# A change to a kernel

A Trainium2 kernel in raw Bass. Each change is traced through the code before it is run; then its result is given, and at the end why.

## The inputs

From the reference program:

~~~python
kernel_name = 'mk_gnn_resnorm_d4_gnn_r8_16e9f8'
~~~

The reference program's inputs, by name, type and shape:

~~~text
x: float32 [6250, 256]
src: int32 [100000]
dst: int32 [100000]
edge_attr3_1x1: float32 [100000, 1, 1]
edge_weight: float32 [100000]
L0_gnn_W1: float32 [256, 256]
L0_gnn_att_src1: float32 [4, 64]
L0_gnn_att_dst1: float32 [4, 64]
L0_gnn_b1: float32 [256]
L0_gnn_W2: float32 [256, 256]
L0_gnn_att_src2: float32 [4, 64]
L0_gnn_att_dst2: float32 [4, 64]
L0_gnn_b2: float32 [256]
L1_gnn_W1_rel: float32 [256, 256]
L1_gnn_b1: float32 [256]
L1_gnn_W1_root: float32 [256, 256]
L1_gnn_W2_rel: float32 [256, 256]
L1_gnn_b2: float32 [256]
L1_gnn_W2_root: float32 [256, 256]
L1_gnn_W3_rel: float32 [256, 256]
L1_gnn_b3: float32 [256]
L1_gnn_W3_root: float32 [256, 256]
L2_gnn_w1: float32 [256, 256]
L2_gnn_gamma1: float32 [256]
L2_gnn_beta1: float32 [256]
L2_gnn_w2: float32 [256, 256]
L2_gnn_eps_weight: float32 [1]
L2_gnn_gamma_h: float32 [256]
L2_gnn_beta_h: float32 [256]
L3_gnn_W: float32 [256, 256]
L3_gnn_w_att_src: float32 [1, 4, 64]
L3_gnn_w_att_dst: float32 [1, 4, 64]
~~~

## The kernel

This version passes the check below. Parts that the changes do not touch are left out, as marked.

~~~python
from contextlib import ExitStack
import concourse.bass as bass
from concourse import mybir
P = 128
N = 6250
E = 100000
D = 256
H = 4
C = D // H
NT = -(-N // P)
NTP = NT + NT % 2
NP = NTP * P
# ... lines 13 to 32 left out
SU_STEPS = SU // 2 + 2
# ... lines 34 to 36 left out
SLOTW = D + 2 * H
MSGW = SLOTW
SUMW = D + 1
LEAD = 2
LOAD = 5
# ... lines 42 to 51 left out
EPS = 1e-5
# ... lines 53 to 61 left out
class Steps:
    def __init__(self, eng, sem):
        self.eng, self.sem, self.n = eng, sem, 0
    def __call__(self, ins):
        ins.then_inc(self.sem, 1)
        self.n += 1
        self.eng.wait_ge(self.sem, self.n)
# ... lines 69 to 74 left out
def pipeline(eng, *parts, slots=2):
    lags = [lag for _, lag in parts]
    peel = -(-(max(lags) + slots) // slots) * slots
    def step(n, r):
        for body, lag in parts:
            if not isinstance(n, int):
                body(n - lag if lag else n, (r - lag) % slots, False)
            elif 0 <= n - lag < NTP:
                body(n - lag, (n - lag) % slots, n - lag < slots)
    for n in range(peel):
        step(n, n % slots)
    with eng.Fori(peel // slots, NTP // slots) as i:
        for r in range(slots):
            step(i * slots + r, r)
    for n in range(NTP // slots * slots, NTP + max(lags)):
        step(n, n % slots)
def before(t, n):
    return isinstance(t, int) and t < n
# ... lines 93 to 96 left out
class Mem:
    def __init__(self, nc, ctx, phase):
        self.nc, self.ctx, self.phase, self.sems = nc, ctx, phase, []
    def sb(self, name, shape, dt=F32):
        return self.ctx.enter_context(self.nc.sbuf_tensor(f"{self.phase}_{name}", shape, dt))
    def ps(self, name, shape, dt=F32):
        return self.ctx.enter_context(self.nc.psum_tensor(f"{self.phase}_{name}", shape, dt))
    def sem(self, name):
        if not self.sems:
            self.ctx.callback(self.clear)
        self.sems.append(self.nc.alloc_semaphore(f"{self.phase}_{name}"))
        return self.sems[-1]
# ... lines 109 to 117 left out
        after = m.sb("after", [P, SC], I32)
# ... lines 119 to 126 left out
        dst_made, src_made, stored, dv = (m.sem(n) for n in ("dst_made", "src_made", "stored", "dve"))
# ... lines 128 to 216 left out
        dv = m.sem(f"dve")
# ... lines 218 to 299 left out
        loaded = Mem(nc, ctx, f"{name}_sorted").sem("loaded")
# ... lines 301 to 312 left out
        cols_made, pads_made, stored = m.sem("cols_made"), m.sem("pads_made"), m.sem("stored")
# ... lines 314 to 345 left out
        self.step_no, self.reached, self.equal, self.equal_at, self.pair, self.at, self.inside = (
            m.sb(n, [P, widest]) for n in ("step_no", "reached", "equal", "equal_at", "pair", "at", "inside"))
        self.in_pair, self.here = m.sb("in_pair", [P, QUAD]), m.sb("here", [P, QUAD])
# ... lines 349 to 352 left out
        self.tile, self.tmp = m.sb("tile", [1, ASTEP]), m.sb("tmp", [1, ASTEP])
# ... lines 354 to 393 left out
        ins = pe.matmul(wide[n][:, 0:NS], k.ones[O, :], mask[O, 0:NS], start=True, stop=True)
# ... lines 395 to 399 left out
        rows = w.rows(q)
# ... lines 401 to 404 left out
        ins = pe.transpose(step_ps[0:rows, q, 5:6], s.pair[0:1, at_q], k.ident[0:1, 0:1])
    ins.then_inc(w.steps_out, 1)
    for n in range(2):
        ins = pe.matmul(wide[n][0:1, 0:NS], s.kind[O, n:n + 1], s.inside[O, 0:NS], start=True, stop=True)
# ... lines 409 to 415 left out
        rows = w.rows(q)
# ... lines 417 to 422 left out
def step_table_on_vector(dve, st, k, s, w, small, wide, step_ps, counted):
    NO, NS, W = w.table.points, w.steps, w.width
    NU, PER_GROUP = w.table.per_unit, w.per_group
    O, WHOLE, WIDE = slice(0, NO), slice(0, NS), slice(0, w.blocks * P + 1)
# ... lines 427 to 431 left out
    st(dve.tensor_scalar(s.rank_i[O], s.rank_i[O], 10, None, op0=ALU.arith_shift_right))
    st(dve.tensor_copy(rank[O, 0:1], s.rank_i[O]))
    st(dve.tensor_scalar(s.tied[O, O], k.iota[O, O], k.partition[O], None, op0=ALU.is_lt))
# ... lines 435 to 453 left out
    at, pair, inside = s.at, s.pair, s.inside
# ... lines 455 to 465 left out
    tile, tmp, tmp_i = s.tile[:, WHOLE], s.tmp[:, WHOLE], s.tmp_i[:, WHOLE]
    def to_whole(values, op, by):
        st(dve.tensor_copy(tmp_i, values))
        st(dve.tensor_scalar(tmp_i, tmp_i, by, None, op0=op))
# ... lines 470 to 474 left out
        rows = slice(0, w.rows(q))
# ... lines 476 to 493 left out
def step_local_on_vector(dve, st, s, w, turn_ps):
    W = w.width
    for q in range(w.blocks):
        rows = slice(0, w.rows(q))
        tile_of, virtual, part, begin, end, of_pair = (w.of_step[rows, q, n:n + 1] for n in range(6))
        base, plain, low, high = (w.limit[rows, q, n:n + 1] for n in range(4))
        st(dve.tensor_scalar(plain, virtual, -1.0, 1.0, op0=ALU.mult, op1=ALU.add))
        st(dve.tensor_tensor(part, part, virtual, ALU.mult))
        st(dve.scalar_tensor_tensor(base, tile_of, float(P), plain, op0=ALU.mult, op1=ALU.mult))
# ... lines 503 to 507 left out
        pair_dst, here = w.pair_dst[rows, q], s.here[rows, 0:W]
        st(dve.tensor_scalar(pair_dst, pair_dst, plain, base, op0=ALU.mult, op1=ALU.subtract))
        st(dve.tensor_scalar(here, s.in_pair[rows, 0:W], low, None, op0=ALU.is_ge))
        st(dve.scalar_tensor_tensor(here, s.in_pair[rows, 0:W], high, here, op0=ALU.is_lt, op1=ALU.mult))
        st(dve.scalar_tensor_tensor(pair_dst, pair_dst, 1.0, here, op0=ALU.add, op1=ALU.mult))
        dve.sem_inc(w.local_made, 1)
    for q in range(w.blocks):
        rows = w.rows(q)
        dve.wait_ge(w.turned, q + 1)
        turned = turn_ps[:, 0:w.chunks * P].rearrange("p (j s) -> p j s", j=w.chunks)
# ... lines 518 to 522 left out
    rows = flat[base:base + ELEM].rearrange("(c e) -> c e", e=P)
    return rows[0:ROWF * P].rearrange("(q p) e -> p q e", p=P), rows[ROWF * P:NROW]
def prelude_phase(nc, k, x, table_x, dst_flat, src_flat, weight_flat, src_dram, weight_dram, row_dram, same_dram,
# ... lines 526 to 532 left out
    WE = D + 2 * H
    XG, XGROUPS = 6, NTP // LOAD
# ... lines 535 to 563 left out
        place_t, has, at = (m.sb(n, [P, P]) for n in ("place_t", "has", "at_place"))
# ... lines 565 to 570 left out
        rows = m.sb("rows", [P, 2, NQ, P])
# ... lines 572 to 574 left out
        w_sb, att, prod = m.sb("w", [P, 2, WE]), m.sb("att", [P, 2, D]), m.sb("prod", [P, 2, D])
# ... lines 576 to 585 left out
        dv, counted, first_counted = m.sem("dve"), m.sem("counted"), m.sem("first_counted")
# ... lines 587 to 598 left out
        stored, part_stored, loaded = (m.sem(n) for n in ("stored", "part_stored", "loaded"))
        w_in, w_ready, started, x_cleared = (m.sem(n) for n in ("w_in", "w_ready", "started", "x_cleared"))
        x_in = [m.sem(f"x_in{n}") for n in range(XGROUPS)]
        h_stored = [m.sem(f"h_stored{n}") for n in range(4)]
        turned, xt_made, summed, h_made = (m.sem(n) for n in ("x_turned", "xt_made", "summed", "h_made"))
# ... lines 604 to 693 left out
            def start(t):
                pool.wait_ge(h_made, t + 1)
                pool.indirect_dma_start(
                    out=start_dram, out_offset=bass.IndirectOffsetOnAxis(ap=k.place[:, t:t + 1], axis=0),
                    in_=k.att[:, t * 2 * H + H:(t + 1) * 2 * H], in_offset=None).then_inc(started, 16)
# ... lines 699 to 722 left out
            def take(t):
                act.wait_ge(turned, t + 1)
                if t >= 2:
                    act.wait_ge(summed, t - 1)
                act.copy(xt[:, t % 2, :], xt_ps[t % 2][:, 0:D]).then_inc(xt_made, 1)
            def store(t):
                act.wait_ge(h_made, t + 1)
                act.dma_start(table_h[t * P:(t + 1) * P, :], h_out[:, t % 4, :]).then_inc(h_stored[t % 4], 16)
# ... lines 731 to 761 left out
            def multiply(t):
                pe.wait_ge(xt_made, t + 1)
                if t >= 2:
                    pe.wait_ge(h_made, t - 1)
                for c in range(2):
                    ins = pe.matmul(h_ps[t % 2][:, 0:WE], xt[:, t % 2, c * P:(c + 1) * P], w_sb[:, c, :],
                                    start=(c == 0), stop=(c == 1))
                ins.then_inc(summed, 1)
# ... lines 770 to 995 left out
        first = acc[0:NR, 2 * H * RL + RL:2 * H * RL + RL + SLOTW]
# ... lines 997 to 1135 left out
                def st(ins):
                    ins.then_inc(chain, 1)
                    done[0] += 1
                    dve.wait_ge(chain, su * CHAIN + done[0])
# ... lines 1140 to 1244 left out
def join_parts_phase(nc, k, name, acc):
    K2 = 2 * NCUT
    W = slice(0, K2)
    with ExitStack() as ctx:
# ... lines 1249 to 1263 left out
        dv, own_made, own_turned, group_made, group_turned = (
            m.sem(n) for n in ("dve", "own_made", "own_turned", "group_made", "group_turned"))
        less_made, weight_made, member_made, summed, added = (
            m.sem(n) for n in ("less_made", "weight_made", "member_made", "summed", "added"))
# ... lines 1268 to 1285 left out
        def _(dve):
# ... lines 1287 to 1314 left out
            for g in range(NCUT // 4):
# ... lines 1316 to 1318 left out
                for r in range(4):
# ... lines 1320 to 1323 left out
                    at = acc[:, bass.ds(tiles[r], MSGW)]
                    dve.tensor_tensor(at, at, sums[n % 4][:, 0:MSGW], ALU.add).then_inc(added, 1)
def sum_messages_phase(nc, k, name, table, acc, steps, src_dram, weight_dram, width, root=None):
    weighted = weight_dram is not None
    with ExitStack() as ctx:
# ... lines 1329 to 1344 left out
        if root is not None:
            w_root, bias, root_dram, row_stats = root
            w_sb = m.sb("w_root", [P, 2, D])
# ... lines 1348 to 1351 left out
            w_in, bias_in, acc_cleared, root_stored = (m.sem(n) for n in ("w_in", "bias_in", "acc_cleared", "root_stored"))
            loaded = [m.sem(f"loaded{s}") for s in range(2)]
# ... lines 1354 to 1402 left out
        def _(act):
            def weigh(i, s, chunks):
                g = i * ROUND + s
                act.wait_ge(gathered[s], i * (16 * U) + 16 * chunks)
                for j in range(chunks):
                    here = ring4[:, s, j, 0:D]
# ... lines 1409 to 1447 left out
        def _(dve):
# ... lines 1449 to 1452 left out
            def add(i, s):
# ... lines 1454 to 1458 left out
                for r in range(2):
                    dve.wait_ge(step_added, u * 2 + (r + 1))
                    at = acc[:, bass.ds(tiles[r], width)]
# ... lines 1462 to 1499 left out
        def _(pe):
            def sum_unit(i, s, first, between=None):
                u = i * 3 + s
                at = nc.values_load_multi_w_load_instructions(
                    steps.sums[0:1, bass.ds(u * 3, 3)], engines=(mybir.EngineType.PE,),
                    min_val=0, max_val=(ROUND * U - 4) * SUMW, skip_runtime_bounds_check_because="made so")[1]
                slots = at[0:2]
# ... lines 1507 to 1556 left out
def project_phase(nc, k, name, table_in, w, att_src, att_dst, bias, table_h, start_dram):
    WE = D + 2 * H
    with ExitStack() as ctx:
        m = Mem(nc, ctx, name)
        w_sb = m.sb("w", [P, 2, WE])
# ... lines 1562 to 1565 left out
        bias_sb = m.sb("bias", [P, WE])
# ... lines 1567 to 1569 left out
        w_in, dv = m.sem("w_in"), m.sem("dve")
        w_ready, started = m.sem("w_ready"), m.sem("started")
        loaded = [m.sem(f"loaded{n}") for n in range(NTP // LOAD)]
        stored = [m.sem(f"stored{s}") for s in range(4)]
        turned, xt_made, summed, h_made = m.sem("turned"), m.sem("xt_made"), m.sem("summed"), m.sem("h_made")
        block = ctx.enter_context(nc.Block())
        @block.sync
        def _(sp):
# ... lines 1578 to 1587 left out
            def store(t, s, first):
                sp.wait_ge(h_made, t + 1)
                sp.dma_start(table_h[bass.ds(t * P, P), :], h_out[:, s, :]).then_inc(stored[s], 16)
# ... lines 1591 to 1594 left out
        def _(pe):
# ... lines 1596 to 1604 left out
            def multiply(t):
                pe.wait_ge(xt_made, t + 1)
                if t >= 2:
                    pe.wait_ge(h_made, t - 1)
                for c in range(2):
                    ins = pe.matmul(h_ps[t % 2][:, 0:WE], xt[:, t % 2, c * P:(c + 1) * P], w_sb[:, c, :],
                                    start=(c == 0), stop=(c == 1))
                ins.then_inc(summed, 1)
# ... lines 1613 to 1618 left out
        def _(act):
            def take(t, s, first):
                act.wait_ge(turned, t + 1)
                if not first:
                    act.wait_ge(summed, t - 1)
                act.copy(xt[:, s, :], xt_ps[s][:, 0:D]).then_inc(xt_made, 1)
            pipeline(act, (take, 0))
        @block.vector
        def _(dve):
# ... lines 1628 to 1632 left out
            def take(t, s, first):
                dve.wait_ge(summed, t + 1)
                if not first:
                    dve.wait_ge(stored[s], (t - s) * 4)
                dve.tensor_copy(k.att[:, bass.ds(t * 2 * H, 2 * H)], h_ps[s % 2][:, D:WE])
                dve.tensor_tensor(h_out[:, s, :], h_ps[s % 2][:, 0:WE], bias_sb[:], ALU.add).then_inc(h_made, 1)
# ... lines 1639 to 1647 left out
SEG = 10
# ... lines 1649 to 1655 left out
def end_project_phase(nc, k, name, acc, table_h, end_bias, w, att_src, att_dst, bias, start_dram):
    WE = D + 2 * H
    BEHIND = SEG + 3
    with ExitStack() as ctx:
# ... lines 1660 to 1666 left out
        w_sb = m.sb("w", [P, 2, WE])
        att = m.sb("att", [P, 2, D])
        prod = m.sb("prod", [P, 2, D])
        bias_sb = m.sb("bias", [P, WE])
# ... lines 1671 to 1675 left out
        dv, w_in, numer_ready, numer_made, w_ready, started = (
# ... lines 1677 to 1679 left out
        stored = [m.sem(f"stored{s}") for s in range(4)]
        weights_made, h_scaled, seg_made = m.sem("weights_made"), m.sem("h_scaled"), m.sem("seg_made")
        turned, xt_made, summed, h_made = m.sem("turned"), m.sem("xt_made"), m.sem("summed"), m.sem("h_made")
        block = ctx.enter_context(nc.Block())
        acc3 = acc.rearrange("p (t w) -> p t w", w=MSGW)
        @block.sync
        def _(sp):
            def load(n):
                rows = table_h[n * SEG * P:(n + 1) * SEG * P, 0:D].rearrange("(t p) d -> p t d", p=P)
                sp.dma_start(h_in[:, n % 2], rows).then_inc(h_loaded[n % 2], 16)
            for n in range(2):
                load(n)
            for c in range(2):
                sp.dma_start(w_sb[:, c, 0:D], w[c * P:(c + 1) * P, :]).then_inc(w_in, 16)
            for n, a in enumerate((att_src, att_dst)):
                sp.dma_start(att[:, n, :], a.rearrange("h c -> (h c)").partition_broadcast(P)).then_inc(w_in, 16)
            sp.dma_start(bias_sb[:, 0:D], bias.partition_broadcast(P)).then_inc(w_in, 16)
# ... lines 1697 to 1707 left out
        def _(act):
            act.wait_ge(numer_ready, 1)
            act.activation(zn[:], zn[:], ACT.Exp)
            act.activation(mx[:], mx[:], ACT.Exp).then_inc(numer_made, 1)
            act.wait_ge(weights_made, 1)
            for i in range(NTP + BEHIND):
# ... lines 1714 to 1723 left out
                if t >= 0:
                    act.wait_ge(turned, t + 1)
                    if t >= 2:
                        act.wait_ge(summed, t - 1)
                    if t == 0:
                        act.wait_ge(end_bias_in, 32)
                    for c in range(2):
                        ins = act.activation(xt[:, t % 2, c * P:(c + 1) * P], xt_ps[t % 2][:, c * P:(c + 1) * P], ACT.Relu,
                                             bias=end_bias_sb[:, c:c + 1])
                    ins.then_inc(xt_made, 1)
        @block.tensor
        def _(pe):
            def turn(t):
# ... lines 1737 to 1740 left out
                for c in range(2):
                    at = t * MSGW + c * P
                    ins = pe.transpose(xt_ps[t % 2][:, c * P:(c + 1) * P], acc[:, at:at + P], k.ident[:])
                ins.then_inc(turned, 1)
            def multiply(t):
                pe.wait_ge(xt_made, t + 1)
                if t >= 4:
                    pe.wait_ge(h_made, t - 3)
                for c in range(2):
                    ins = pe.matmul(h_ps[t % 4][:, 0:WE], xt[:, t % 2, c * P:(c + 1) * P], w_sb[:, c, :],
                                    start=(c == 0), stop=(c == 1))
                ins.then_inc(summed, 1)
# ... lines 1753 to 1759 left out
        def _(dve):
# ... lines 1761 to 1765 left out
            dve.wait_ge(w_in, 80)
            weights_with_scores(dve, st, w_sb, att, prod)
            dve.sem_inc(w_ready, 1)
            for i in range(NTP + BEHIND):
                if i < NTP:
# ... lines 1771 to 1773 left out
                    if j == SEG - 1:
                        here = acc3[:, n * SEG:(n + 1) * SEG, 0:D]
                        st(ins)
                        dve.wait_ge(h_scaled, n + 1)
                        dve.tensor_tensor(here, here, h_in[:, n % 2], ALU.add).then_inc(seg_made, 1)
                t = i - BEHIND
                if t >= 0:
                    dve.wait_ge(summed, t + 1)
# ... lines 1782 to 1812 left out
def end_norm_phase(nc, k, name, acc, table_h, own, residual, table_out, out):
    with ExitStack() as ctx:
# ... lines 1815 to 1823 left out
        mean = m.sb("mean", [P, NTP])
        var = m.sb("var", [P, NTP])
        tmp = m.sb("tmp", [P, NTP])
        eps = m.sb("eps", [P, 1])
        dv, numer_ready, numer_made, weights_made = (
# ... lines 1829 to 1831 left out
        h_scaled, seg_made, var_made, root_made, norm_ready, normed, stored = (
            m.sem(n) for n in ("h_scaled", "seg_made", "var_made", "root_made", "norm_ready", "normed", "stored"))
        block = ctx.enter_context(nc.Block())
        acc3 = acc.rearrange("p (t w) -> p t w", w=MSGW)
# ... lines 1836 to 1839 left out
        def _(sp):
            for n, s, ts in segs:
                if n >= 2:
                    sp.wait_ge(seg_made, n - 1)
                if own:
                    sp.dma_start(h_in[:, s], rows(table_h, ts)[:, :, 0:D]).then_inc(h_loaded[s], 16)
                sp.dma_start(x_in[:, s], rows(residual, ts)).then_inc(x_loaded[s], 16)
            n_stored = 0
            for n, s, ts in segs:
                sp.wait_ge(normed, n + 1)
                stop = ts.stop if out is None else min(N // P, ts.stop)
                to = table_out if out is None else out
                sp.dma_start(to[ts.start * P:stop * P, :].rearrange("(t p) d -> p t d", p=P),
                             acc3[:, ts.start:stop, 0:D]).then_inc(stored, 16)
                n_stored += 16
                if stop < ts.stop:
                    sp.dma_start(out[stop * P:N, :], acc3[0:N % P, stop, 0:D]).then_inc(stored, 16)
# ... lines 1857 to 1859 left out
        def _(act):
# ... lines 1861 to 1871 left out
            def norm(n, ts):
                act.wait_ge(norm_ready, n + 1)
                for t in range(ts.start, ts.stop):
                    here = acc3[:, t, 0:D]
                    ins = act.activation(here, here, ACT.Identity, scale=var[:, t:t + 1], bias=mean[:, t:t + 1])
                ins.then_inc(normed, 1)
            if own:
                act.wait_ge(numer_ready, 1)
                act.activation(zn[:], zn[:], ACT.Exp)
                act.activation(mx[:], mx[:], ACT.Exp).then_inc(numer_made, 1)
            act.wait_ge(weights_made, 1)
            for n, s, ts in segs + [(len(segs), 0, None)]:
                if ts is not None:
                    scale_rows(n, s, ts)
                if n:
                    _, _, last = segs[n - 1]
                    act.wait_ge(var_made, n)
                    act.activation(var[:, last], var[:, last], ACT.Sqrt, bias=eps[:]).then_inc(root_made, 1)
# ... lines 1890 to 1893 left out
        def _(dve):
# ... lines 1895 to 1902 left out
            def finish(n, ts):
                dve.wait_ge(root_made, n + 1)
                st(dve.reciprocal(var[:, ts], var[:, ts]))
                st(dve.scalar_tensor_tensor(mean[:, ts], mean[:, ts], -1.0, var[:, ts], op0=ALU.mult, op1=ALU.mult))
                dve.sem_inc(norm_ready, 1)
            for n, s, ts in segs:
                here = acc3[:, ts, 0:D]
# ... lines 1910 to 1926 left out
                st(dve.tensor_tensor(tmp[:, ts], stats[:, ts, 1], stats[:, ts, 4], ALU.subtract))
                st(dve.tensor_tensor(tmp[:, ts], tmp[:, ts], tmp[:, ts], ALU.mult))
                st(dve.tensor_scalar(tmp[:, ts], tmp[:, ts], 0.25, None, op0=ALU.mult))
                st(dve.tensor_tensor(var[:, ts], stats[:, ts, 2], stats[:, ts, 5], ALU.add))
                st(dve.scalar_tensor_tensor(var[:, ts], var[:, ts], 1.0 / D, tmp[:, ts], op0=ALU.mult, op1=ALU.add))
                dve.sem_inc(var_made, 1)
                if n:
                    finish(n - 1, segs[n - 1][2])
            finish(len(segs) - 1, segs[-1][2])
def layernorm_phase(nc, k, name, acc, table_out, out, made_stats=None):
    with ExitStack() as ctx:
        m = Mem(nc, ctx, name)
        stats = made_stats or m.sb("stats", [P, NTP, 6])
        mean = m.sb("mean", [P, NTP])
        var = m.sb("var", [P, NTP])
        tmp = m.sb("tmp", [P, NTP])
        eps = m.sb("eps", [P, 1])
        dv, var_made, root_made = m.sem("dve"), m.sem("var_made"), m.sem("root_made")
        centred, normed, stored = m.sem("centred"), m.sem("normed"), m.sem("stored")
        block = ctx.enter_context(nc.Block())
        acc3 = acc.rearrange("p (t w) -> p t w", w=MSGW)
        segs = [(n, slice(n * SEG, (n + 1) * SEG)) for n in range(NTP // SEG)]
        @block.scalar
        def _(act):
            act.wait_ge(var_made, 1)
            act.activation(var[:], var[:], ACT.Sqrt, bias=eps[:]).then_inc(root_made, 1)
        @block.vector
        def _(dve):
            st = Steps(dve, dv)
            st(dve.memset(eps[:], EPS))
            if not made_stats:
                for t in range(NTP):
                    ins = dve.bn_stats(stats[:, t, :], acc3[:, t, 0:D])
                st(ins)
            st(dve.tensor_tensor(mean[:], stats[:, :, 1], stats[:, :, 4], ALU.add))
            st(dve.tensor_scalar(mean[:], mean[:], 0.5, None, op0=ALU.mult))
            st(dve.tensor_tensor(tmp[:], stats[:, :, 1], stats[:, :, 4], ALU.subtract))
            st(dve.tensor_tensor(tmp[:], tmp[:], tmp[:], ALU.mult))
            st(dve.tensor_scalar(tmp[:], tmp[:], 0.25, None, op0=ALU.mult))
            st(dve.tensor_tensor(var[:], stats[:, :, 2], stats[:, :, 5], ALU.add))
            st(dve.scalar_tensor_tensor(var[:], var[:], 1.0 / D, tmp[:], op0=ALU.mult, op1=ALU.add))
            dve.sem_inc(var_made, 1)
            dve.wait_ge(root_made, 1)
            st(dve.reciprocal(var[:], var[:]))
            for n, ts in segs:
                for t in range(ts.start, ts.stop):
                    ins = dve.tensor_scalar(acc3[:, t, 0:D], acc3[:, t, 0:D], mean[:, t:t + 1], var[:, t:t + 1],
                                            op0=ALU.subtract, op1=ALU.mult)
                ins.then_inc(normed, 1)
        @block.sync
        def _(sp):
            n_stored = 0
            for n, ts in segs:
                sp.wait_ge(normed, n + 1)
                if out is None:
                    parts = [(table_out, ts.stop)]
                else:
                    parts = [(out, min(N // P, ts.stop))]
                for table, stop in parts:
                    sp.dma_start(table[ts.start * P:stop * P, :].rearrange("(t p) d -> p t d", p=P),
                                 acc3[:, ts.start:stop, 0:D]).then_inc(stored, 16)
                    n_stored += 16
                if out is not None and stop < ts.stop:
                    sp.dma_start(out[stop * P:N, :], acc3[0:N % P, stop, 0:D]).then_inc(stored, 16)
# ... lines 1991 to 2105 stand in the diff
    with ExitStack() as ctx:
        m = Mem(nc, ctx, name)
        w_in_sb = m.sb("w_in_sb", [P, 2, 2, D])
        wT = m.sb("wT", [P, 2, 2, D])
        zT = m.sb("zT", [P, 2, NP])
        n_norm = m.sb("n_norm", [P, NP])
        xin = m.sb("xin", [P, 4, D])
        yin = m.sb("yin", [P, 2, D])
        yT = m.sb("yT", [P, 2, D])
        eps_w = m.sb("eps_w", [P, 1])
        cols = m.sb("cols", [P, 4, 2])
        tile_stats = m.sb("tile_stats", [P, 2, NT * 6])
        block_stats = m.sb("block_stats", [P, 2, len(blocks) * 6])
        mv = m.sb("mv", [P, 2, 2])
        root = m.sb("root", [P, 2])
        scale = m.sb("scale", [P, 2])
        bias = m.sb("bias", [P, 2])
        eps = m.sb("eps", [P, 1])
        deg = m.sb("deg", [P, P])
        degT = m.sb("degT", [P, P])
        ps = [m.ps(f"ps{n}", [P, 512]) for n in range(6)]
        small_in, dv = m.sem("small_in"), m.sem("dve")
# ... lines 2128 to 2130 left out
        loaded = [m.sem(f"loaded{s}") for s in range(4)]
        y_made, turned, yT_made, summed, z_made = (m.sem(n) for n in ("y_made", "turned", "yT_made", "summed", "z_made"))
        var_made, root_made, scale_made, relu_made = (m.sem(n) for n in ("var_made", "root_made", "scale_made", "relu_made"))
# ... lines 2134 to 2138 left out
        acc3 = acc.rearrange("p (t w) -> p t w", w=MSGW)
        @block.sync
        def _(sp):
            for n, w in enumerate((w1, w2)):
                for c in range(2):
                    sp.dma_start(w_in_sb[:, n, c, :], w[c * P:(c + 1) * P, :]).then_inc(small_in, 16)
            for n, v in enumerate((gamma1, beta1, gamma_h, beta_h)):
# ... lines 2146 to 2148 left out
            def load(t, s, first):
                if not first:
                    sp.wait_ge(y_made, t - 3)
                sp.dma_start(xin[:, s, :], table_in[bass.ds(t * P, P), :]).then_inc(loaded[s], 16)
            pipeline(sp, (load, 0), slots=4)
# ... lines 2154 to 2157 left out
            sp.wait_ge(y_made, NTP)
            def load2(t, s, first):
                if not first:
                    sp.wait_ge(done2, t - 3)
                sp.dma_start(xin[:, s, :], table_in[bass.ds(t * P, P), :]).then_inc(loaded2[s], 16)
            pipeline(sp, (load2, 0), slots=4)
        @block.tensor
        def _(pe):
# ... lines 2166 to 2173 left out
            pe.transpose(ps[2][:, 0:P], deg[:], k.ident[:]).then_inc(deg_turned, 1)
            pe.wait_ge(wT_made, 1)
            pe.wait_ge(degT_made, 1)
            def turn(t, s, first):
                pe.wait_ge(y_made, t + 1)
# ... lines 2179 to 2182 left out
                ins.then_inc(turned, 1)
            def multiply(t, s, first):
                pe.wait_ge(yT_made, t + 1)
                if not first:
                    pe.wait_ge(z_made, t - 1)
                for o in range(2):
                    for c in range(2):
                        ins = pe.matmul(ps[2 + s][:, o * P:(o + 1) * P], wT[:, 0, c, o * P:(o + 1) * P],
                                        yT[:, s, c * P:(c + 1) * P], start=(c == 0), stop=(c == 1))
                ins.then_inc(summed, 1)
# ... lines 2193 to 2213 left out
        def _(act):
            act.wait_ge(deg_made, 1)
            act.activation(deg[:, 0:NTP], deg[:, 0:NTP], ACT.Sqrt).then_inc(deg_made, 1)
            def tile(t, s, first):
                act.wait_ge(turned, t + 1)
                if not first:
                    act.wait_ge(summed, t - 1)
                act.copy(yT[:, s, :], ps[s][:, 0:D]).then_inc(yT_made, 1)
            pipeline(act, (tile, 0))
            def root_of_var(n):
                act.wait_ge(var_made, n + 1)
                act.activation(root[:], mv[:, :, 1], ACT.Sqrt, bias=eps[:]).then_inc(root_made, 1)
                act.wait_ge(scale_made, n + 1)
            root_of_var(0)
            for b, w in blocks:
                for o in range(2):
                    ins = act.activation(zT[:, o, b:b + w], zT[:, o, b:b + w], ACT.Relu,
                                         bias=bias[:, o:o + 1], scale=scale[:, o:o + 1])
                ins.then_inc(relu_made, 1)
            root_of_var(1)
            def out_tile(t, s, first):
                if first:
                    act.wait_ge(summed, NTP)
                else:
                    act.wait_ge(turned2, t - 1)
                for o in range(2):
                    ins = act.activation(yT[:, s, o * P:(o + 1) * P], zT[:, o, bass.ds(t * P, P)], ACT.Relu,
                                         bias=bias[:, o:o + 1], scale=scale[:, o:o + 1])
# ... lines 2242 to 2244 left out
        def _(dve):
# ... lines 2246 to 2248 left out
            dve.tensor_scalar(deg[:, 0:NTP], acc3[:, :, MSG_ONE], 1.0, None, op0=ALU.max).then_inc(deg_made, 1)
# ... lines 2250 to 2253 left out
            dve.tensor_copy(degT[:], ps[2][:, 0:P]).then_inc(degT_made, 1)
# ... lines 2255 to 2259 left out
            def tile(t, s, first):
                dve.wait_ge(loaded[s], (t - s) * 4 + 16)
                if not before(t, 2):
                    dve.wait_ge(turned, t - 1)
                dve.scalar_tensor_tensor(yin[:, s % 2, :], xin[:, s, :], eps_w[:], acc[:, bass.ds(t * MSGW, D)],
                                         op0=ALU.mult, op1=ALU.add).then_inc(y_made, 1)
            def take(t, s, first):
                dve.wait_ge(summed, t + 1)
                dve.tensor_copy(zT[:, :, bass.ds(t * P, P)], ps[2 + s % 2][:, 0:D].rearrange("p (c n) -> p c n", c=2)).then_inc(z_made, 1)
            def stat_tile(t, s, first):
                w = max(0, min(P, N - t * P)) if isinstance(t, int) else P
                if w:
                    dve.wait_ge(z_made, t + 1)
                    for o in range(2):
                        dve.bn_stats(tile_stats[:, o, bass.ds(t * 6, 6)], zT[:, o, bass.ds(t * P, w)]).then_inc(stats_made, 1)
            pipeline(dve, (tile, 0), (take, 2), (stat_tile, 3), slots=4)
            dve.wait_ge(stats_made, 2 * NT)
            def stat(n, stats):
                for o in range(2):
                    st(dve.bn_aggr(mv[:, o, :], stats[:, o]))
                dve.sem_inc(var_made, 1)
                dve.wait_ge(root_made, n + 1)
                st(dve.reciprocal(root[:], root[:]))
                st(dve.tensor_tensor(scale[:], root[:], cols[:, 2 * n, :], ALU.mult))
                st(dve.tensor_tensor(bias[:], mv[:, :, 0], scale[:], ALU.mult))
                st(dve.tensor_tensor(bias[:], cols[:, 2 * n + 1, :], bias[:], ALU.subtract))
                dve.sem_inc(scale_made, 1)
            stat(0, tile_stats)
            dve.wait_ge(norm_in, 16)
            for n, (b, w) in enumerate(blocks):
# ... lines 2290 to 2294 left out
                for o in range(2):
                    dve.bn_stats(block_stats[:, o, n * 6:(n + 1) * 6], zT[:, o, b:min(b + w, N)]).then_inc(stats_made, 1)
# ... lines 2297 to 2309 left out
def build_program(nc, a, out):
# ... lines 2311 to 2326 left out
    with ExitStack() as ctx:
        m = Mem(nc, ctx, "k")
        k.iota = m.sb("iota", [P, P])
        k.ident = m.sb("ident", [P, P])
        k.before = m.sb("before", [P, P])
        k.ones = m.sb("ones", [P, P])
        rows = m.sb("rows", [P, 5 * ASTEP // 4], I32)
# ... lines 2334 to 2344 left out
        with ExitStack() as sort_ctx:
# ... lines 2346 to 2349 left out
            with nc.If(unsorted > 0):
                sort_phase(nc, k, "low", LOW, False, rec_hi)
                sort_phase(nc, k, "high", HIGH, True, rec_hi)
# ... lines 2353 to 2356 left out
        root_dram = dram("root_dram", (NP, D))
        norm_dram = dram("norm_dram", (NP,))
        table_0, table_1, table_2 = tables
        def with_acc(name, body):
            with ExitStack() as ac:
                body(Mem(nc, ac, name).sb("acc", [P, NTP * MSGW])[:])
        g0, g1, g2, g3 = ({n[7:]: v for n, v in a.items() if n.startswith(f"L{l}_gnn_")} for l in range(4))
        def attend(name, acc, weighted):
            attend_phase(nc, k, f"{name}a", table_h, acc, attend_steps, src_dram, row_dram, same_dram, start_dram,
                         dst_dram, dist_flat if weighted else None)
            join_parts_phase(nc, k, f"{name}j", acc)
        def layers_0(acc):
            attend("l0a", acc, False)
            end_project_phase(nc, k, "l0e", acc, table_h, g0["b1"], g0["W2"], g0["att_src2"], g0["att_dst2"], g0["b2"], start_dram)
            attend("l0b", acc, False)
            end_norm_phase(nc, k, "l0n", acc, table_h, True, table_x, table_1, None)
        def layer_3(acc):
            attend("l3", acc, True)
            end_norm_phase(nc, k, "l3n", acc, table_h, False, table_1, None, out)
        prelude_phase(nc, k, a["x"], table_x, dst_flat, src_flat, weight_flat, src_dram, weight_dram, row_dram, same_dram,
                      part_dram, break_dram, cut_dram, sum_steps, attend_steps, g0["W1"], g0["att_src1"], g0["att_dst1"],
                      table_h, start_dram)
        row_stats = m.sb("row_stats", [P, NTP, 6])
        with_acc("l0", layers_0)
        def conv(name, table_in, w_rel, w_root, bias, table_out, residual):
# ... lines 2382 to 2393 stand in the diff
                                   g2["eps_weight"], g2["gamma_h"], g2["beta_h"], norm_dram, row_stats)
            layernorm_phase(nc, k, "l2n", acc, table_1, None, row_stats)
        with_acc("l2", batch)
        project_phase(nc, k, "l3p", table_1, g3["W"], g3["w_att_src"], g3["w_att_dst"], None, table_h, start_dram)
        with_acc("l3", layer_3)
def kernel(**inputs):
    import numpy as np
    import concourse.bacc as bacc
    from concourse.bass_utils import run_bass_kernel_spmd
    nc = bacc.Bacc("TRN2", target_bir_lowering=False, num_devices=1)
    arrays, args = {}, {}
    for name, value in inputs.items():
        arrays[name] = np.ascontiguousarray(value)
        args[name] = nc.dram_tensor(name, arrays[name].shape, mybir.dt.from_np(arrays[name].dtype),
                                    kind="ExternalInput").ap()
    out = nc.dram_tensor("out", (N, D), F32, kind="ExternalOutput").ap()
    build_program(nc, args, out)
    return run_bass_kernel_spmd(nc, [arrays], core_ids=[0]).results[0]["out"]
~~~

## The check

Each version is built for the chip and then run in the instruction-level simulator with its race detector on. The run must end, and the outputs must be finite and agree with the reference within bounds. A version can fail by a data race, a semaphore race, a deadlock, NaN or inf, wrong values, a read of memory that it has not written, or a refusal by the build. The simulator fills memory that was never written with NaN and refuses most reads of bytes that still belong to an earlier tile.

## Change 1, to the kernel above

~~~diff
--- before.py
+++ after.py
@@ -1991,115 +1991,210 @@
                     n_stored += 16
             sp.wait_ge(stored, n_stored)
 def graph_conv_phase(nc, k, name, acc, root_dram, w_rel, table_out, residual, row_stats):
+    normal = residual is not None
+    SLOTS = 8
+    SEGS = ((0, 16), (16, 34), (34, NTP))
     with ExitStack() as ctx:
         m = Mem(nc, ctx, name)
         w_sb = m.sb("w", [P, 2, D])
-        root = m.sb("root", [P, 4, D])
-        res = m.sb("res", [P, 4, D])
-        aggT = m.sb("aggT", [P, 2, D])
-        y = m.sb("y", [P, 2, D])
-        y_out = m.sb("y_out", [P, 4, D])
-        low = m.sb("low", [P, 2, D])
-        t_ps = [m.ps(f"t_ps{s}", [P, 512]) for s in range(2)]
-        y_ps = [m.ps(f"y_ps{s}", [P, 512]) for s in range(2)]
-        w_in = m.sem("w_in")
-        loaded = [m.sem(f"loaded{s}") for s in range(4)]
+        root = m.sb("root", [P, SLOTS, D])
+        res = m.sb("res", [P, SLOTS, D]) if normal else None
+        aggT = m.sb("aggT", [P, 3, D])
+        y = m.sb("y", [P, 3, D])
+        grown = m.sb("grown", [P, 3, D])
+        high = m.sb("high", [P, 3, D])
+        y_out = None if normal else m.sb("y_out", [P, 4, D])
+        mean, var, tmp = (m.sb(n, [P, NTP]) for n in ("mean", "var", "tmp"))
+        eps = m.sb("eps", [P, 1])
+        t_ps = [m.ps(f"t_ps{s}", [P, 512]) for s in range(3)]
+        y_ps = [m.ps(f"y_ps{s}", [P, 512]) for s in range(4)]
+        w_in, dv = m.sem("w_in"), m.sem("dve")
+        loaded = [m.sem(f"loaded{s}") for s in range(SLOTS)]
+        res_loaded = [m.sem(f"res_loaded{s}") for s in range(SLOTS)]
         stored = [m.sem(f"stored{s}") for s in range(4)]
-        turned, aggT_made, summed = m.sem("turned"), m.sem("aggT_made"), m.sem("summed")
-        res_loaded = [m.sem(f"res_loaded{s}") for s in range(4)]
-        low_made, exp_made, y_made, y_summed, lowered, elu_made = (
-            m.sem(n) for n in ("low_made", "exp_made", "y_made", "y_summed", "lowered", "elu_made"))
+        turned, aggT_made, summed, y_summed = (m.sem(n) for n in ("turned", "aggT_made", "summed", "y_summed"))
+        exp_made, high_made, low_made, y_made = (m.sem(n) for n in ("exp_made", "high_made", "low_made", "y_made"))
+        var_made, root_made, norm_ready, normed, last_normed, x_stored = (
+            m.sem(n) for n in ("var_made", "root_made", "norm_ready", "normed", "last_normed", "x_stored"))
         block = ctx.enter_context(nc.Block())
+        acc3 = acc.rearrange("p (t w) -> p t w", w=MSGW)
         @block.sync
         def _(sp):
             for c in range(2):
                 sp.dma_start(w_sb[:, c, :], w_rel[c * P:(c + 1) * P, :]).then_inc(w_in, 16)
-            def load(t, s, first):
-                if not first:
-                    sp.wait_ge(y_summed, t - 3)
-                sp.dma_start(root[:, s, :], root_dram[bass.ds(t * P, P), :]).then_inc(loaded[s], 16)
-            pipeline(sp, (load, 0), slots=4)
+            def store_rows(a, b):
+                rows = table_out[a * P:b * P, :].rearrange("(t p) d -> p t d", p=P)
+                sp.dma_start(rows, acc3[:, a:b, 0:D]).then_inc(x_stored, 16)
+            for t in range(NTP):
+                if t >= SLOTS:
+                    sp.wait_ge(y_summed, t - SLOTS + 1)
+                sp.dma_start(root[:, t % SLOTS, :], root_dram[t * P:(t + 1) * P, :]).then_inc(loaded[t % SLOTS], 16)
+                if normal and t == NTP - 6:
+                    sp.wait_ge(normed, SEGS[0][1])
+                    store_rows(0, SEGS[0][1])
+            if normal:
+                middle = (SEGS[1][0] + SEGS[1][1]) // 2
+                sp.wait_ge(normed, middle)
+                store_rows(SEGS[1][0], middle)
+                sp.wait_ge(normed, SEGS[1][1])
+                store_rows(middle, SEGS[1][1])
+                middle = (SEGS[2][0] + SEGS[2][1]) // 2
+                sp.wait_ge(last_normed, middle - SEGS[2][0])
+                store_rows(SEGS[2][0], middle)
+                sp.wait_ge(last_normed, SEGS[2][1] - SEGS[2][0])
+                store_rows(middle, SEGS[2][1])
+                sp.wait_ge(x_stored, 16 * 5)
         @block.scalar
         def _(act):
-            def take(t, s, first):
+            def take(t):
                 act.wait_ge(turned, t + 1)
-                if not first:
-                    act.wait_ge(summed, t - 1)
-                act.copy(aggT[:, s, :], t_ps[s][:, 0:D]).then_inc(aggT_made, 1)
-            def exp(t, s, first):
-                act.wait_ge(low_made, t + 1)
-                act.activation(low[:, s, :], low[:, s, :], ACT.Exp).then_inc(exp_made, 1)
-            pipeline(act, (take, 0), (exp, 2))
+                if t >= 3:
+                    act.wait_ge(summed, t - 2)
+                act.copy(aggT[:, t % 3, :], t_ps[t % 3][:, 0:D]).then_inc(aggT_made, 1)
+            def elu_parts(t):
+                act.wait_ge(y_summed, t + 1)
+                if t >= 3:
+                    act.wait_ge(y_made, t - 2)
+                act.activation(grown[:, t % 3, :], y[:, t % 3, :], ACT.Exp).then_inc(exp_made, 1)
+                if normal:
+                    act.activation(high[:, t % 3, :], y[:, t % 3, :], ACT.Relu).then_inc(high_made, 1)
+            def root_of_var(n):
+                a, b = SEGS[n]
+                act.wait_ge(var_made, n + 1)
+                act.activation(var[:, a:b], var[:, a:b], ACT.Sqrt, bias=eps[:]).then_inc(root_made, 1)
+            def norm(t):
+                here = acc3[:, t, 0:D]
+                act.activation(here, here, ACT.Identity, scale=var[:, t:t + 1], bias=mean[:, t:t + 1]).then_inc(normed, 1)
+            to_norm = []
+            for i in range(NTP + 2):
+                if i < NTP:
+                    take(i)
+                if i >= 2:
+                    elu_parts(i - 2)
+                if normal:
+                    for n, (a, b) in enumerate(SEGS[:2]):
+                        if i == b + 5:
+                            root_of_var(n)
+                        if i == b + 7:
+                            act.wait_ge(norm_ready, n + 1)
+                            to_norm += range(a, b)
+                    if to_norm:
+                        norm(to_norm.pop(0))
+            if normal:
+                for t in to_norm:
+                    norm(t)
+                root_of_var(2)
         @block.tensor
         def _(pe):
             def turn(t):
-                if t >= 2:
-                    pe.wait_ge(aggT_made, t - 1)
+                if t >= 3:
+                    pe.wait_ge(aggT_made, t - 2)
                 for c in range(2):
                     at = t * MSGW + c * P
-                    ins = pe.transpose(t_ps[t % 2][:, c * P:(c + 1) * P], acc[:, at:at + P], k.ident[:])
+                    ins = pe.transpose(t_ps[t % 3][:, c * P:(c + 1) * P], acc[:, at:at + P], k.ident[:])
                 ins.then_inc(turned, 1)
             def multiply(t):
                 pe.wait_ge(aggT_made, t + 1)
-                if t >= 2:
-                    pe.wait_ge(y_summed, t - 1)
+                if t >= 4:
+                    pe.wait_ge(y_summed, t - 3)
                 for c in range(2):
-                    ins = pe.matmul(y_ps[t % 2][:, 0:D], aggT[:, t % 2, c * P:(c + 1) * P], w_sb[:, c, :],
+                    ins = pe.matmul(y_ps[t % 4][:, 0:D], aggT[:, t % 3, c * P:(c + 1) * P], w_sb[:, c, :],
                                     start=(c == 0), stop=(c == 1))
                 ins.then_inc(summed, 1)
             turn(0)
             turn(1)
             pe.wait_ge(w_in, 32)
             for t in range(NTP):
-                multiply(t)
                 if t + 2 < NTP:
                     turn(t + 2)
+                multiply(t)
         @block.vector
         def _(dve):
-            def start(t, s, first):
-                b = s % 2
+            st = Steps(dve, dv)
+            st(dve.memset(eps[:], EPS))
+            def start(t):
                 dve.wait_ge(summed, t + 1)
-                dve.wait_ge(loaded[s], (t - s) * 4 + 16)
-                if not before(t, 2):
-                    dve.wait_ge(y_made, t - 1)
-                dve.tensor_tensor(y[:, b, :], y_ps[b][:, 0:D], root[:, s, :], ALU.add).then_inc(y_summed, 1)
+                dve.wait_ge(loaded[t % SLOTS], (t // SLOTS + 1) * 16)
+                if t >= 3:
+                    dve.wait_ge(y_made, t - 2)
+                dve.tensor_tensor(y[:, t % 3, :], y_ps[t % 4][:, 0:D], root[:, t % SLOTS, :], ALU.add).then_inc(y_summed, 1)
+            def above(t):
                 dve.wait_ge(y_summed, t + 1)
-                dve.tensor_scalar(low[:, b, :], y[:, b, :], 0.0, None, op0=ALU.min).then_inc(low_made, 1)
-            def finish(t, s, first):
-                b = s % 2
+                dve.tensor_scalar(high[:, t % 3, :], y[:, t % 3, :], 0.0, -1.0, op0=ALU.max, op1=ALU.add).then_inc(high_made, 1)
+            def finish(t):
                 dve.wait_ge(exp_made, t + 1)
-                dve.tensor_scalar(low[:, b, :], low[:, b, :], -1.0, None, op0=ALU.add).then_inc(lowered, 1)
-                dve.wait_ge(lowered, t + 1)
-                if residual is None:
-                    if not first:
-                        dve.wait_ge(stored[s], (t - s) * 4)
-                    dve.scalar_tensor_tensor(y_out[:, s, :], y[:, b, :], 0.0, low[:, b, :],
-                                             op0=ALU.max, op1=ALU.add).then_inc(y_made, 1)
-                else:
-                    dve.scalar_tensor_tensor(y[:, b, :], y[:, b, :], 0.0, low[:, b, :],
-                                             op0=ALU.max, op1=ALU.add).then_inc(elu_made, 1)
-                    dve.wait_ge(elu_made, t + 1)
-                    dve.wait_ge(res_loaded[s], (t - s) * 4 + 16)
-                    dve.tensor_tensor(acc[:, bass.ds(t * MSGW, D)], y[:, b, :], res[:, s, :], ALU.add).then_inc(y_made, 1)
-            def stat(t, s, first):
-                dve.wait_ge(y_made, t + 1)
-                dve.bn_stats(row_stats[:].rearrange("p t s -> p (t s)")[:, bass.ds(t * 6, 6)], acc[:, bass.ds(t * MSGW, D)])
-            pipeline(dve, (start, 0), (finish, 1), *([] if residual is None else [(stat, 2)]), slots=4)
+                dve.wait_ge(high_made, t + 1)
+                if t >= 4:
+                    dve.wait_ge(stored[t % 4], t // 4 * 16)
+                dve.scalar_tensor_tensor(y_out[:, t % 4, :], grown[:, t % 3, :], 1.0, high[:, t % 3, :],
+                                         op0=ALU.min, op1=ALU.add).then_inc(y_made, 1)
+            def join(t):
+                dve.wait_ge(high_made, t + 1)
+                dve.scalar_tensor_tensor(grown[:, t % 3, :], grown[:, t % 3, :], 1.0, high[:, t % 3, :],
+                                         op0=ALU.min, op1=ALU.add).then_inc(low_made, 1)
+            def with_residual(t):
+                dve.wait_ge(low_made, t + 1)
+                dve.wait_ge(res_loaded[t % SLOTS], (t // SLOTS + 1) * 16)
+                dve.scalar_tensor_tensor(acc3[:, t, 0:D], grown[:, t % 3, :], -1.0, res[:, t % SLOTS, :],
+                                         op0=ALU.add, op1=ALU.add).then_inc(y_made, 1)
+            def statistics(n):
+                ts = slice(*SEGS[n])
+                st(dve.tensor_tensor(mean[:, ts], row_stats[:, ts, 1], row_stats[:, ts, 4], ALU.add))
+                st(dve.tensor_scalar(mean[:, ts], mean[:, ts], 0.5, None, op0=ALU.mult))
+                st(dve.tensor_tensor(tmp[:, ts], row_stats[:, ts, 1], row_stats[:, ts, 4], ALU.subtract))
+                st(dve.tensor_tensor(tmp[:, ts], tmp[:, ts], tmp[:, ts], ALU.mult))
+                st(dve.tensor_scalar(tmp[:, ts], tmp[:, ts], 0.25, None, op0=ALU.mult))
+                st(dve.tensor_tensor(var[:, ts], row_stats[:, ts, 2], row_stats[:, ts, 5], ALU.add))
+                st(dve.scalar_tensor_tensor(var[:, ts], var[:, ts], 1.0 / D, tmp[:, ts], op0=ALU.mult, op1=ALU.add))
+                dve.sem_inc(var_made, 1)
+            def factors(n):
+                ts = slice(*SEGS[n])
+                dve.wait_ge(root_made, n + 1)
+                st(dve.reciprocal(var[:, ts], var[:, ts]))
+                st(dve.scalar_tensor_tensor(mean[:, ts], mean[:, ts], -1.0, var[:, ts], op0=ALU.mult, op1=ALU.mult))
+                dve.sem_inc(norm_ready, 1)
+            if not normal:
+                for i in range(NTP + 1):
+                    if i < NTP:
+                        start(i)
+                    if i >= 1:
+                        finish(i - 1)
+                    if i < NTP:
+                        above(i)
+            else:
+                for i in range(NTP + 3):
+                    if i < NTP:
+                        start(i)
+                    if 1 <= i <= NTP:
+                        join(i - 1)
+                    if 2 <= i <= NTP + 1:
+                        with_residual(i - 2)
+                    if i >= 3:
+                        dve.wait_ge(y_made, i - 2)
+                        ins = dve.bn_stats(row_stats[:, i - 3, :], acc3[:, i - 3, 0:D])
+                    for n, (a, b) in enumerate(SEGS):
+                        if i == b + 2:
+                            st(ins)
+                            statistics(n)
+                        if i == b + 5:
+                            factors(n)
+                factors(2)
+                for t in range(*SEGS[2]):
+                    dve.tensor_scalar(acc3[:, t, 0:D], acc3[:, t, 0:D], var[:, t:t + 1], mean[:, t:t + 1],
+                                      op0=ALU.mult, op1=ALU.add).then_inc(last_normed, 1)
         @block.gpsimd
         def _(pool):
-            if residual is None:
-                def store(t, s, first):
+            for t in range(NTP):
+                if normal:
+                    if t >= SLOTS:
+                        pool.wait_ge(y_made, t - SLOTS + 1)
+                    pool.dma_start(res[:, t % SLOTS, :], residual[t * P:(t + 1) * P, :]).then_inc(res_loaded[t % SLOTS], 16)
+                else:
                     pool.wait_ge(y_made, t + 1)
-                    pool.dma_start(table_out[bass.ds(t * P, P), :], y_out[:, s, :]).then_inc(stored[s], 16)
-                pipeline(pool, (store, 0), slots=4)
+                    pool.dma_start(table_out[t * P:(t + 1) * P, :], y_out[:, t % 4, :]).then_inc(stored[t % 4], 16)
+            if not normal:
                 for s in range(4):
                     pool.wait_ge(stored[s], (NTP + 3 - s) // 4 * 16)
-            else:
-                def load_res(t, s, first):
-                    if not first:
-                        pool.wait_ge(y_made, t - 3)
-                    pool.dma_start(res[:, s, :], residual[bass.ds(t * P, P), :]).then_inc(res_loaded[s], 16)
-                pipeline(pool, (load_res, 0), slots=4)
 def batch_norm_layer_phase(nc, k, name, acc, table_in, w1, gamma1, beta1, w2, eps_weight, gamma_h, beta_h, norm_dram, row_stats):
     NB = 512
     blocks = [(b, min(NB, NP - b)) for b in range(0, NP, NB)]
@@ -2382,12 +2477,10 @@
             def rest(acc):
                 sum_messages_phase(nc, k, f"{name}a", table_in, acc, sum_steps, src_dram, None, D, (w_root, bias, root_dram, row_stats))
                 graph_conv_phase(nc, k, f"{name}c", acc, root_dram, w_rel, table_out, residual, row_stats)
-                if residual is not None:
-                    layernorm_phase(nc, k, f"{name}n", acc, table_0, None, row_stats)
             with_acc(name, rest)
         conv("l1a", table_1, g1["W1_rel"], g1["W1_root"], g1["b1"], table_0, None)
         conv("l1b", table_0, g1["W2_rel"], g1["W2_root"], g1["b2"], table_2, None)
-        conv("l1c", table_2, g1["W3_rel"], g1["W3_root"], g1["b3"], None, table_1)
+        conv("l1c", table_2, g1["W3_rel"], g1["W3_root"], g1["b3"], table_0, table_1)
         def batch(acc):
             sum_messages_phase(nc, k, "l2a", table_0, acc, sum_steps, src_dram, weight_dram, D + 1)
             batch_norm_layer_phase(nc, k, "l2b", acc, table_0, g2["w1"], g2["gamma1"], g2["beta1"], g2["w2"],
~~~

### Trace

1. Hunks in order.
- Head of `graph_conv_phase`: `normal`, `SLOTS = 8`, `SEGS`; `root`/`res` grow to 8 slots, `aggT`/`y` to 3; `grown`, `high`, `mean`, `var`, `tmp`, `eps` are new, `low` goes; PSUM becomes 3 `t_ps` plus 4 `y_ps`; new semaphores.
- `sync`: unrolled root loads and, for `normal`, five stores of `acc3`.
- `scalar`: `take`, `elu_parts`, `root_of_var`, `norm`.
- `tensor`: slots 3 and 4, `turn(t + 2)` before `multiply(t)`.
- `vector`: new ELU, residual, statistics, factors and last-segment normalisation.
- `gpsimd`: residual loads or stores.
- Callers: `layernorm_phase` after conv is dropped; l1c gets `table_out=table_0`.

2. Constants. N=6250 gives NT=49, NTP=50. SEGS is (0,16), (16,34), (34,50). MSGW is 264, so `acc` takes 52,800 B per partition. The phase takes about 31 KiB when `normal`, far below the 208 KiB usable. PSUM is 7 tiles of 2 KiB against 8 banks. Whether a longer-lived PSUM tile exists is in left-out lines; the printed batch-norm phase takes 6 banks.

3. PSUM and `aggT` slots. Does `turn(3)` overwrite `t_ps[0]` early? It waits `aggT_made >= 1`, which is `take(0)`. `take(3)` waits `summed >= 1`, so `aggT[0]` has been consumed by `multiply(0)`. `multiply(4)` waits `y_summed >= 1`, so `start(0)` has read `y_ps[0]`. Middle trip t=25: `turn(27)` waits `aggT_made >= 25`, `take(24)`, same slot 0. Last: `multiply(49)` waits `y_summed >= 46`, `start(45)`, slot 1. No bank sees two engines unordered.

4. Can putting `turn(t+2)` first deadlock? It needs `take(t-1)`, which needs `turned >= t`, issued two trips before, and `multiply(t-4)`. Both precede it on PE. ACT's `take(i)` needs `turn(i)`, issued at PE trip i-2 after `multiply(i-3)`, which needs `start(i-7)`. No cycle here.

5. Root slots. Load 8 waits `y_summed >= 1`, so `start(0)` has read slot 0. `start(t)` waits `loaded[t%8] >= (t//8+1)*16`; t=49 gives slot 1, 112, and tiles 1,9,...,49 are seven loads. The next load of a slot cannot start before the last one is consumed, so increments on one semaphore do not mix. `res` follows the same rule: load t waits `y_made >= t-7`, which is `with_residual(t-8)`.

6. `y`, `grown`, `high` when `normal`. `start(3)` waits `y_made >= 1`; `with_residual(0)` follows `low_made 1`, whose `join(0)` waited `high_made >= 1`. Does `join` lack a wait for Exp? The Exp and the Relu that increments `high_made` run on ACT, whose queue the Trainium skill calls strict FIFO. The printed pair `act.activation(zn...)` then `mx` with one `numer_made` relies on the same completion. That page does not spell out completion order for ACT, so this is the thinner of the edges; semaphores there fire on completion of the later Relu. `elu_parts(3)` waits `y_made >= 1`, so `grown[0]` and `high[0]` are free. `with_residual(t)` waits `low_made >= t+1`, covering the DVE read-after-write.

7. Non-normal path. `above(t)` waits `y_summed >= t+1`; `finish(t)` waits `exp_made` and `high_made`. `above(3)` rewrites `high[0]` after `start(3)` waited `y_made >= 1`, that is `finish(0)`. `start(3)` rewrites `y[0]` after `finish(0)`, which waited for both readers. `y_out[t%4]` waits `stored >= t//4*16`: t=4 waits 16, t=49 waits 192, the count of tiles 1..45. Final pool waits are 13, 13, 12, 12 transfers, matching 50 tiles.

8. Values: `max(y,0)-1 + min(exp(y),1)` is ELU. For `normal`, Relu plus `min(exp,1)`, then `-1 + res`: the same. The old code took `min(y,0)` before Exp; the new Exp sees positive y. Can it overflow? If y exceeds about 88, `grown` holds inf, then `op0=ALU.min` with 1.0 gives 1, so no inf reaches an output. A check that rejects an intermediate inf would bite only if y is that large; the inputs do not show it. This stays open as a risk.

9. DVE/ACT handshake of segment 0. DVE trip 18: `bn_stats(15)`, `st(ins)`, `statistics(0)`, `var_made`=1. It needs `join(17)`, from ACT trip 19. ACT trip 21 waits `var_made >= 1` after `elu_parts(19)`, which needs `start(19)`: DVE has already passed trip 18. DVE trip 21 `factors(0)` waits `root_made >= 1`, and its `join(20)` needs ACT trip 22, after the root. ACT trip 23 waits `norm_ready >= 1` after `elu_parts(21)`, needing `start(21)`, issued earlier in that DVE trip. No cycle.

10. Segment 1: statistics at DVE 36, root at ACT 39, factors at DVE 39 (whose join needs ACT 40), `norm_ready >= 2` at ACT 41. Norms: 0..15 on trips 23..38, 16..26 on 41..51, and 27..33 in the closing loop. Total 34. Segment 2: statistics at DVE i=52, the last of `range(53)`. The i=55 branch never runs, but `factors(2)` stands after the loop, waiting `root_made >= 3`, after ACT's `root_of_var(2)`. ACT needs nothing later from DVE. Closed.

11. In-place normalisation of `acc`. `norm(0)` writes tile 0; was it still being read? `turn(0)` finished before `summed 1`, and `bn_stats(0..15)` precede `st(ins)` on DVE, before `norm_ready`. Later DVE writes touch tiles 17 and up. `var[:, 0:16]` read by norms is disjoint from `var[:, 16:34]` written by `statistics(1)`. `eps` is set by `st(memset)` before `var_made`.

12. Stores. SP at t=44 waits `normed >= 16`, reached on ACT trip 38, while roots up to 44 are already requested; no starvation. Then 25 for tiles 16..24, 34, and `last_normed` 8 for tiles 34..41, 16 for the rest. Five stores give 80, equal to `16 * 5`. `table_0` has no reader in this phase: roots come from `root_dram`, residual from `table_1`, messages from `table_2` earlier. Rows 0..6399 are all written, so `batch` reads complete data.

13. Statistics formula matches the removed call of `layernorm_phase`: var, Sqrt with eps, reciprocal; the new code then takes `-mean*rstd` as bias. Identity with scale/bias on ACT and mult/add on DVE agree. Third `norm_ready` and the normal path's `exp_made` are unused counts; neither blocks a wait.

14. Weighing: no cycle, missing count or unordered reuse was found. The riskiest access is `norm(t)` rewriting `acc3` while DVE continues; `act.wait_ge(norm_ready, n + 1)`, behind `st(ins)`, closes it. The residual doubts are an intermediate Exp overflow and unseen PSUM use. The forecast is a pass.

Verdict before the run: it passes the check (chance of passing: 82 in 100).

### Result

The version produced NaN or inf.

~~~text
NonfiniteError: dt.float32@l1ac_y_set:[[768, 128], [1, 256]]_acted has 100 nonfinite elements, 0.30517578125%
~~~

## Trying a fix

Step 8 left this fault open. In `l1ac`, `ACT.Exp` on `y` gives 100 nonfinite elements of 128 × 256, 0.305 %; the check rejects them before `op0=ALU.min`. A repair must bound the Exp's input; `elu_parts` serves both paths.

~~~diff
--- before.py
+++ after.py
@@ -2015,4 +2015,5 @@
         turned, aggT_made, summed, y_summed = (m.sem(n) for n in ("turned", "aggT_made", "summed", "y_summed"))
         exp_made, high_made, low_made, y_made = (m.sem(n) for n in ("exp_made", "high_made", "low_made", "y_made"))
+        clipped = m.sem("clipped")
         var_made, root_made, norm_ready, normed, last_normed, x_stored = (
             m.sem(n) for n in ("var_made", "root_made", "norm_ready", "normed", "last_normed", "x_stored"))
@@ -2056,5 +2057,7 @@
                 if t >= 3:
                     act.wait_ge(y_made, t - 2)
-                act.activation(grown[:, t % 3, :], y[:, t % 3, :], ACT.Exp).then_inc(exp_made, 1)
+                act.activation(grown[:, t % 3, :], y[:, t % 3, :], ACT.Relu, scale=-1.0).then_inc(clipped, 1)
+                act.wait_ge(clipped, t + 1)
+                act.activation(grown[:, t % 3, :], grown[:, t % 3, :], ACT.Exp, scale=-1.0).then_inc(exp_made, 1)
                 if normal:
                     act.activation(high[:, t % 3, :], y[:, t % 3, :], ACT.Relu).then_inc(high_made, 1)
~~~

`Relu` with scale -1 gives max(-y, 0), and Exp with scale -1 gives exp(min(y, 0)), at most 1, so the overflow goes and the later min changes nothing. `clipped` orders the in-place read, and the `y_made` wait still guards the slot. One more semaphore is needed. The main risk is a second fault in the `normal` path, which the stopped run had not reached. Chance of passing: 85 in 100.

The patched version passed the check.

The run confirms that bounding Exp's argument removes the nonfinite values, and that the `normal` path, which the stopped run had not reached, passes too; the patched version was not run on a chip. The patch cures the fault. It gives up the single activation that wrote `grown` from `y`: each tile now takes a second one and a wait on `clipped` between them. The min with 1.0 in `finish` and `join` is now redundant.

## Why change 1 failed

The printed check lists NaN or inf as a failure apart from wrong values, and here it was applied to an intermediate: a later minimum does not excuse it. Before the change `dve.tensor_scalar(low..., y..., 0.0, None, op0=ALU.min)` kept Exp's argument at or below 0.

On a chip the later minimum should return 1 and leave the output right, so likely only the checker objects. Not run.

The trace in hindsight. Step 8 reached the place, and what it says holds, but it left the risk open: "A check that rejects an intermediate inf would bite only if y is that large; the inputs do not show it." Step 14 kept it among its residual doubts and still forecast a pass, though only the removed clamp had made the size of `y` irrelevant. The printed code gave no bound: `y` is a matmul of summed messages plus a root term, with E/N = 16 edges per node on average and no clamp before Exp.

Step 6's thin edge, `join` waiting `high_made` but not `exp_made`, belongs to the `normal` path. The patched version keeps it and passed with the race detector on: the Relu that increments `high_made` comes after Exp on the same engine.

Step 4 miscounts once: `turn(t + 2)` needs `take(t-1)` and so `turn(t-1)`, which PE issued at trip t-3, three trips before and not two; its conclusion of no cycle stands. Steps 10 and 12 hold, with 16 norms on trips 23 to 38 and five stores giving 80.

To carry over. When a rewrite moves a clamp from before an Exp to after it, look for a printed bound on the Exp's argument. Without one, a later minimum with 1 does not help under a check that rejects inf in intermediates.
